# A change to a kernel

A Trainium2 kernel in raw Bass. Each change is traced through the code before it is run; then its result is given, and at the end why.

## The kernel

This version passes the check below. Parts that the changes do not touch are left out, as marked.

~~~python
from contextlib import ExitStack
import math
import concourse.bass as bass
from concourse import mybir
F32 = mybir.dt.float32
BF16 = mybir.dt.bfloat16
I16 = mybir.dt.int16
I32 = mybir.dt.int32
U32 = mybir.dt.uint32
ALU = mybir.AluOpType
ACT = mybir.ActivationFunctionType
X = mybir.AxisListType.X
P = 128
TILES = 14
# ... lines 15 to 20 stand in the diff
PAIR_RING = 4
TOP16 = (1 << 15) - 1
NEG_SLOPE, LN_EPS, DEN_EPS = 0.2, 1e-5, 1e-16
# ... lines 24 to 27 left out
def sizes(N, E):
    chunks = -(-E // CHUNK)
# ... lines 30 to 34 left out
class At:
    def __init__(self, k, mul, off):
        self.k, self.mul, self.off = k, mul, off
    def number(self, lead=0):
        return self.k * self.mul + (self.off + lead)
    def slot(self, lead=0, ring=None):
        return (self.off + lead) % (ring or self.mul)
    def landed(self, dmas, lead=0, ring=None):
        ring = ring or self.mul
        return self.k * (16 * dmas * (self.mul // ring)) + 16 * dmas * ((self.off + lead) // ring + 1)
class Ticks:
    def __init__(self, sem, names, back):
        self.sem, self.names, self.back, self.at = sem, names.split(), back, 0
        assert len(set(self.names)) == len(self.names)
    def mark(self, name, ins):
        assert self.names[self.at % len(self.names)] == name, (name, self.names[self.at % len(self.names)])
        self.at += 1
        ins.then_inc(self.sem, 1)
    def value(self, name, at, lead=0):
        n = len(self.names)
        return at.k * (n * at.mul) + ((at.off + lead + self.back) * n + self.names.index(name) + 1)
    def wait(self, eng, name, at, lead=0):
        eng.wait_ge(self.sem, self.value(name, at, lead))
    def skip(self, eng, names, at):
        i = self.names.index(names[0])
        assert self.names[i:i + len(names)] == list(names) and self.at % len(self.names) == i
        eng.wait_ge(self.sem, self.value(names[0], at) - 1)
        eng.sem_inc(self.sem, len(names))
        self.at += len(names)
    def credit(self, eng, ahead=(), rounds=0):
        full = self.back - (rounds or bool(ahead))
        self.at = self.names.index(ahead[0]) if ahead else 0
        eng.sem_inc(self.sem, len(self.names) * full + self.at)
    def rest(self, eng, ahead, then=None):
        n, a = self.names.index(then[0]) if then else len(self.names), self.at
        assert self.names[a - len(ahead):a] == list(ahead)
        if a < n:
            eng.wait_ge(self.sem, len(self.names) * (self.back - 1) + a)
            eng.sem_inc(self.sem, n - a)
        self.at = n if then else 0
def build(nc, x, src_t, dst, W, att_src, att_dst, g_bias, g_gamma, g_beta, Wr, br, W1, b1, W2, b2,
          f_gamma, f_beta, out, N, E):
    D = x.shape[1]
    H, C = att_src.shape
    NE, _, F = W1.shape
    KD, KF = D // P, F // P
    chunks, STEPS, BLOCKS, GROUPS = sizes(N, E)
    HC1 = H * (C + 1)
    ONE, AS, AD = HC1, HC1 + 1, HC1 + 1 + H
    TW = AD + H
    R5 = 1 + H
    SR = R5 * TILES
    SHIFT, HAS = HC1, HC1 + H
    AW = HAS + 1
    SCHED = 256
# ... lines 90 to 99 left out
    with ExitStack() as ctx:
        def sb(name, shape, dt=F32):
            return ctx.enter_context(nc.sbuf_tensor(name, shape, dt))
        def sem(name):
            return ctx.enter_context(nc.semaphore(name))
# ... lines 105 to 110 stand in the diff
        iota_col = sb("iota_col", [P, 1])
        ones = sb("ones", [P, P])
        eps = sb("eps", [P, 1])
# ... lines 114 to 116 left out
        wx = sb("wx", [P, KD, D + 2 * H])
# ... lines 118 to 120 left out
        y1 = sb("y1", [P, PAIR_RING, 2, 2])
# ... lines 122 to 129 left out
        step_tab = sb("step_tab", [1, 2, SCHED], I32)
# ... lines 131 to 133 left out
        turn = sb("turn", [1, 3])
        idx = [sb(f"idx{i}", [P, TILES], I32) for i in range(RING)]
        dst_s = sb("dst_s", [SR, 2, P], I16)
# ... lines 137 to 142 stand in the diff
        oh_b = sb("oh_b", [P, TILES, P], BF16)
        ohT = sb("ohT", [P, 2, TILES, P + 2], BF16)
        wcur = sb("wcur", [P, 2, 2])
        node = sb("node", [P, 2])
        sel = sb("sel", [P, RING])
        mask = sb("mask", [P, RING])
        newseg = sb("newseg", [SR, 2, P + 1])
        pen = sb("pen", [SR, 2, P])
        asrc = sb("asrc", [P, SR])
# ... lines 152 to 166 left out
        we = sb("we", [P, TILES, H])
        acc = sb("acc", [P, AW])
        carry = sb("carry", [1, AW])
        r_t = sb("r_t", [1, 1])
        r_m = sb("r_m", [1, 2, H])
        r_d = sb("r_d", [1, 2 * H])
# ... lines 173 to 181 left out
        ln2 = sb("ln2", [P, 4])
# ... lines 183 to 196 left out
        ft = sb("ft", [P, QB])
        fv = sb("fv", [P, QB])
        fh = sb("fh", [P, QB])
# ... lines 200 to 205 stand in the diff
            return flat[:, at:at + math.prod(shape)].rearrange(
                f"p ({' '.join(names)}) -> p {' '.join(names)}", **dict(zip(names, shape)))
        n_in, n_row, n_xT = PAIR_RING * 2 * D, PAIR_RING * 2 * TW, 4 * KD * P
        x_in = part(flat_msg, 0, PAIR_RING, 2, D)
        row_out = part(flat_msg, n_in, PAIR_RING, 2, TW)
        xT = part(flat_msg, n_in + n_row, 2, 2, KD, P)
        w_att = part(flat_msg, n_in + n_row + n_xT, KD, 2, D)
        hT = part(flat_msg, 0, 2 * KF, GROUP)
        fxn = part(flat_msg, 2 * TILES * HC1 - 2 * QB * D, 2, QB, D)
        assert 2 * TILES * HC1 - 2 * QB * D >= max(TILES * HC1, 2 * KF * GROUP)
# ... lines 216 to 221 stand in the diff
        w2_sb = part(flat_rows, slot_size + n_w, 2, KF, D)
        fo = part(flat_rows, slot_size + 2 * n_w, 2, QB, D)
        fxT = part(flat_rows, 3 * slot_size, 2, KD, GROUP)
# ... lines 225 to 234 left out
        s_dst16 = sem("s_dst16")
        s_first_idx = sem("s_first_idx")
        s_idx = [sem(f"s_idx{i}") for i in range(RING)]
# ... lines 238 to 243 stand in the diff
        s_fb1 = sem("s_fb1")
        s_fw2 = sem("s_fw2")
        s_fx = [sem(f"s_fx{i}") for i in range(3)]
        s_stored = sem("s_stored")
        s_const = sem("s_const")
        s_pool = sem("s_pool")
# ... lines 250 to 252 left out
        s_nested = sem("s_nested")
        s_granted = sem("s_granted")
        s_dve_held = sem("s_dve_held")
        s_sp_held = sem("s_sp_held")
        s_turn = sem("s_turn")
        p1_pe = Ticks(sem("p1_pe"), "T* R0 R1", 4)
        p1_dve = Ticks(sem("p1_dve"), "xT* stats* mv*", 4)
        p1_act = Ticks(sem("p1_act"), "row0 lg0 row1 lg1 ln* rstd*", 4)
# ... lines 261 to 272 stand in the diff
        ROOT = "v vh seed sq0 t0 r0 sq1 t1 r1 sq2 t2 rstd".split()
        DVE3_A = ["st", "mv"] + ROOT + ["xn", "xT"]
        ROOT2 = [n + "'" for n in ROOT]
        HID = [f"h{i}" for i in range(2 * KF)]
        dve3 = Ticks(sem("dve3"), " ".join(DVE3_A) + " res b2 st2 mv2 " + " ".join(ROOT2) + " gam normed out", 2)
        act3 = Ticks(sem("act3"), " ".join(HID), 2)
        pe3 = Ticks(sem("pe3"), " ".join(HID) + " half xT out", 2)
        sp3 = Ticks(sem("sp3"), "stored", 3)
# ... lines 281 to 283 left out
        psS = bank[5]
        psT, psR, psM = bank[0][0:SR, 0:P], bank[0][:, P:P + SR], bank[0][:, P + SR:P + 4 * SR]
        psO = [bank[i][:, :].bitcast(BF16)[:, 0:TILES // 2 * P] for i in (1, 2)]
# ... lines 287 to 292 stand in the diff
        psY = [bank[i][:, :].rearrange("p (q d) -> p q d", d=D) for i in (6, 7)]
        N_ATT = 3
# ... lines 295 to 307 left out
        def head_cols(ap):
            return ap.rearrange("p (h c) -> p h c", h=H)
        def over(ap, n):
            return ap.unsqueeze(len(ap.shape)).to_broadcast([*ap.shape, n])
# ... lines 312 to 332 stand in the diff
        @block.sync
        def _(sp):
            sp.dma_start(wx[:, :, 0:D], W.rearrange("(k p) n -> p k n", p=P)).then_inc(s_w, 16)
# ... lines 336 to 351 left out
            sp.dma_start(wide, dst[0:P * EP].rearrange("(p e) -> p e", p=P)).then_inc(s_wide, 16)
# ... lines 353 to 367 left out
            def load_edges(at):
                slot = at.slot(1)
                c = sp.value_load(step_tab[0:1, 1, bass.ds(at.number(5), 1)], min_val=0, max_val=chunks - 1)
                sp.dma_start(idx[slot][:, :], src_t[bass.ds(c * P, P), :]).then_inc(s_idx[slot], 16)
            def load_dst(slot, c):
                sp.dma_start(dst_s[:, slot, :], dst16.rearrange("(t o e) -> t o e", o=1, e=P)
                             [bass.ds(c * TILES, TILES), :, :].to_broadcast([TILES, R5, P])).then_inc(s_dst[slot], 16)
                sp.dma_start(dst_b[:, slot, :], dst16.rearrange("(a e) -> a e", e=CHUNK)
                             [bass.ds(c, 1), :].to_broadcast([P, CHUNK])).then_inc(s_dst[slot], 16)
            def load_window(at, lead):
                slot = at.slot(lead)
# ... lines 379 to 388 stand in the diff
                    dve2.wait(sp, "ohT^", at)
                    hold(sp, s_sp_held)
                    load_dst(at.slot(0, 2), sp.value_load(step_tab[0:1, 1, bass.ds(at.number(4), 1)],
                                                          min_val=0, max_val=chunks - 1))
                if prev and at.off > 1:
                    sp.wait_ge(s_mid, at.k * (16 * RING) + 16 * (at.off - 1))
                    hold(sp, s_sp_held)
                sp2.skip(sp, ["stored"], at)
                if prev:
                    dve2.wait(sp, "xmid", at)
                    hold(sp, s_sp_held)
                    w = sp.value_load(step_tab[0:1, 0, bass.ds(at.number(-1), 1)], min_val=0, max_val=N)
# ... lines 401 to 407 stand in the diff
            sp.dma_start(dst16[0:P * EP].rearrange("(p e) -> p e", p=P), narrow).then_inc(s_dst16, 16)
            pairs(SCHED_AT[1], PAIRS // PAIR_RING * PAIR_RING)
            for at in each_pair(PAIRS // PAIR_RING * PAIR_RING, PAIRS):
                pair(at, False)
            total = steps_to_run(sp)
# ... lines 413 to 417 left out
                sp.wait_ge(s_tab[j], 16 * (len(range(j, PAIRS, PAIR_RING)) + 1))
                sp.wait_ge(s_x[j], 16 * len(range(j, LOADED, PAIR_RING)))
# ... lines 420 to 425 stand in the diff
                sp.dma_start(fx[:, at.slot(lead), :, :],
                             x_mid[bass.ds(at.number(lead) * GROUP, GROUP), :].rearrange("(q p) d -> p q d", p=P))\
                  .then_inc(s_fx[at.slot(lead)], 16)
            dve2.wait(sp, MSGS[-1], last, -2)
            hold(sp, s_sp_held)
            act2.wait(sp, "msgs", last, -2)
# ... lines 432 to 436 left out
            for slot in range(RING):
                for sem_, n in ((s_idx, (total + (RING + RING - 1 - slot)) // RING * 16),
                                (s_win, (total + (2 + RING - 1 - slot)) // RING * 32)):
                    sp.wait_ge(sem_[slot], n)
# ... lines 441 to 446 stand in the diff
            for i, e in enumerate(picked):
                sp.dma_start(w1_sb[:, i, :, :],
                             W1[bass.ds(e, 1), :, :].rearrange("o (k p) f -> p (o k) f", p=P)).then_inc(s_fw1[i], 16)
                sp.dma_start(b1_sb[:, i, :], b1[bass.ds(e, 1), :].rearrange("o (k p) -> p (o k)", p=P),
                             allow_slow_non_contiguous=True).then_inc(s_fb1, 16)
            for i, e in enumerate(picked):
                sp.dma_start(w2_sb[:, i, :, :],
                             W2[bass.ds(e, 1), :, :].rearrange("o (k p) f -> p (o k) f", p=P)).then_inc(s_fw2, 16)
                sp.dma_start(b2_sb[:, i, :], b2[bass.ds(e, 1), :].to_broadcast([P, D])).then_inc(s_fw2, 16)
            sp.wait_ge(s_mid, total * 16)
# ... lines 457 to 481 left out
        def _(pool):
# ... lines 483 to 485 left out
            pool.memset(eps[:, :], LN_EPS).then_inc(s_const, 1)
            pool.memset(zeros[:, :], 0.0).then_inc(s_const, 1)
            pool.memset(ident[:, :], 0.0).then_inc(s_const, 1)
# ... lines 489 to 491 left out
            pool.memset(row_out[:, :, :, :], 1.0).then_inc(s_pool, 1)
            pool.memset(newseg[:, :, :], 1.0).then_inc(s_pool, 1)
            pool.memset(acc[:, :], 1.0).then_inc(s_pool, 1)
            pool.memset(carry[:, :], 0.0).then_inc(s_pool, 1)
# ... lines 496 to 517 stand in the diff
                hold(pool, s_granted)
                dve2.wait(pool, MSGS[-1], at, -3)
                hold(pool, s_granted)
                if at.off > -1:
                    pool.wait_ge(s_turn, at.k * (2 * RING) + 2 * (at.off + 1))
# ... lines 523 to 529 stand in the diff
                    pool.indirect_dma_start(rows[:, slot, t, :], None, table,
                                            bass.IndirectOffsetOnAxis(ap=idx[slot][:, t:t + 1], axis=0),
                                            bounds_check=None, oob_is_err=False).then_inc(s_rows[slot], 16)
            walk(pool, total, gather)
            last = behind(total)[0]
            act2.wait(pool, "msgs", last, -3)
# ... lines 536 to 542 stand in the diff
            pe.wait_ge(s_const, 6)
            pe.wait_ge(s_w, 16)
            for k in range(KD):
                pe.matmul(psW[:, 0:D], ones[:, :], wx[:, k, 0:D], start=(k == 0), stop=(k == KD - 1))
            p1_pe.credit(pe, ahead=["T*"])
            def transpose_pair(at, lead):
                pe.wait_ge(s_x[at.slot(lead)], at.landed(1, lead))
                p1_dve.wait(pe, "xT*", at, lead - 3)
                for b in range(2):
                    for k in range(KD):
                        mm = pe.transpose(psX[(at.off + lead) % 2][:, b, k, :],
# ... lines 554 to 558 left out
            for k in range(KD):
                mm = pe.matmul(psW[:, D:], ones[:, :], wx[:, k, D:], start=(k == 0), stop=(k == KD - 1))
            mm.then_inc(s_once, 1)
            pe.wait_ge(s_setup, N_WX)
            def pair(at, more):
# ... lines 564 to 567 left out
                p1_dve.wait(pe, "xT*", at, -1)
                for b in range(2):
                    p1_act.wait(pe, ("lg0", "lg1")[b], at, -2)
                    for k in range(KD):
                        mm = pe.matmul(psH[at.off % 2 * 2 + b], xT[:, at.off % 2, b, k, :], wx[:, k, :],
# ... lines 573 to 584 left out
            for i in range(2):
                for half in range(2):
                    mm = pe.matmul(psS[:, i * SCHED + half * P:i * SCHED + (half + 1) * P], ones[:, :], s_diag[:, i, half, :],
                                   start=True, stop=True)
            mm.then_inc(s_once, 1)
            pairs(SCHED_AT[1], PAIRS // PAIR_RING * PAIR_RING)
            for at in each_pair(PAIRS // PAIR_RING * PAIR_RING, PAIRS):
                pair(at, at.number() < PAIRS - 1)
            p1_act.wait(pe, "lg1", each_pair(PAIRS - 1, PAIRS)[0])
# ... lines 594 to 604 stand in the diff
                            act2.wait(pe, "msgs0", at, lead)
                        elif t == TILES - ACT_TILES // 2:
                            act2.wait(pe, "msgs", at, lead)
                        elif t % 2 == 0 and t // 2 < len(MSGS):
                            dve2.wait(pe, MSGS[t // 2], at, lead)
                        mm = pe.matmul(psA, oh[:, of, t, :], msg[:, of, t, :], start=(t == 0), stop=(t == TILES - 1))
                    pe2.mark(name, mm)
                if ahead:
                    dve2.wait(pe, "LAST_LO*", at)
                    act2.wait(pe, "oh_b*", at)
                    for t in range(TILES):
                        mm = pe.matmul(psM[:, t * 3 * R5:(t + 1) * 3 * R5], oh_b[:, t, :],
# ... lines 617 to 620 left out
                if prev:
                    sums(range(EARLY, TILES), q, -1, "agg")
                else:
                    pe2.skip(pe, ["agg"], at)
# ... lines 625 to 630 stand in the diff
                    act2.wait(pe, "oh*", at)
                    for t in range(TILES):
                        ps, c = psO[2 * t // TILES], t % (TILES // 2) * P
# ... lines 634 to 640 stand in the diff
                        mm = pe.matmul(psE[:, t * 6 * H:(t + 1) * 6 * H], ohT[:, q, t, 0:P],
                                       adsh_p[:, :, :].rearrange("p a r -> p (a r)"), start=True, stop=True)
                    pe2.mark("expand*", mm)
                else:
                    pe2.skip(pe, ["expand*"], at)
                if own:
                    act2.wait(pe, "acc", at)
# ... lines 648 to 650 left out
                if prev:
                    act2.wait(pe, "lhs", at)
                    dve2.wait(pe, "mv_m", at, -1)
                    pe2.mark("router", pe.matmul(psZ, m_lhs[:, s:s + 1], x_o[:, s, 0:D + 1], start=False, stop=False,
# ... lines 655 to 660 stand in the diff
            walk(pe, total, step)
            last, over_last = behind(total)
            step(last, -2, 0)
            step(over_last, -2, -1)
            pe3.credit(pe, ahead=["xT"])
            def transpose_rows(at, lead):
                dve3.wait(pe, "xn", at, lead - 1)
                dve3.wait(pe, "xT", at, lead - 2)
                for k in range(KD):
                    for q in range(QB):
                        mm = pe.transpose(psF[k][:, q * P:(q + 1) * P],
                                          fxn[:, at.slot(lead), q, k * P:(k + 1) * P], ident[:, :])
                pe3.mark("xT", mm)
            def group(at):
                dve3.wait(pe, "xT", at, -1)
                for f in range(2 * KF):
# ... lines 677 to 682 left out
                    for k in range(KD):
                        mm = pe.matmul(u, w1_sb[:, e, k, fk * P:(fk + 1) * P], fxT[:, at.slot(), k, :],
# ... lines 685 to 688 left out
                for q in range(QB):
# ... lines 690 to 692 left out
                    for f in range(2 * KF):
# ... lines 694 to 696 left out
                        mm = pe.matmul(psY[q // 2][:, q % 2, :], hT[:, f, q * P:(q + 1) * P], w2_sb[:, e, fk, :],
                                       start=(f == 0), stop=(f == 2 * KF - 1))
                pe3.mark("out", mm)
            def last_group(at):
                n = QL * P
                dve3.wait(pe, "xT", at, -1)
                for f in range(2 * KF):
# ... lines 704 to 706 left out
                    for k in range(KD):
                        mm = pe.matmul(psU[f % len(psU)][:, 0:n], w1_sb[:, e, k, fk * P:(fk + 1) * P],
# ... lines 709 to 712 left out
                for q in range(QL):
                    for f in range(2 * KF):
# ... lines 715 to 717 left out
                        mm = pe.matmul(psY[q // 2][:, q % 2, :], hT[:, f, q * P:(q + 1) * P], w2_sb[:, e, fk, :],
# ... lines 719 to 722 left out
            fin_act.wait(pe, "lhs", fin)
# ... lines 724 to 726 left out
            for k in range(KD):
                mm = pe.matmul(bank[3][:, k:k + 1], zrow[0:1, k * P:(k + 1) * P], ones[0:1, 0:1], start=True, stop=True)
            mm.then_inc(s_once, 1)
            pe.wait_ge(s_setup, N_MEAN + 1)
            pe.wait_ge(s_fwr, 64)
            for k in range(KD):
                mm = pe.matmul(bank[4][0:1, 0:NE], zcol[:, k:k + 1], wr_sb[:, k, :], start=(k == 0), stop=(k == KD - 1))
            mm.then_inc(s_once, 1)
            pe.wait_ge(s_setup, N_TOP)
            pe.matmul(bank[5][:, 0:2], ones[0:1, :], rt[0:1, WTOP, 0:2], start=True, stop=True).then_inc(s_once, 1)
            pe.wait_ge(s_setup, N_TOP + 1)
            with pe.Fori(0, (GROUPS - 1) // 2) as k:
                for j in range(2):
                    group(At(k, 2, j))
            last_group(At(0, 2, GROUPS - 1))
        @block.scalar
# ... lines 743 to 754 stand in the diff
                p1_act.mark("ln*", act.activation(y1[:, s, :, 0], mv1[:, s, :, 1], ACT.Ln, bias=eps[:, 0:1]))
                p1_act.wait(act, "ln*", at, lead - 1)
                p1_act.mark("rstd*", act.activation(y1[:, s, :, 1], y1[:, s, :, 0], ACT.Exp, scale=-0.5))
# ... lines 758 to 773 left out
            with act.Fori(0, PAIRS // PAIR_RING) as k:
                for j in range(PAIR_RING):
# ... lines 776 to 786 stand in the diff
                        ins = act.activation(to[:, i * half:(i + 1) * half, :],
                                             psO[i].rearrange("p (t n) -> p t n", n=P), ACT.Copy)
                    return ins
                def messages(tiles, name):
                    for t in tiles:
                        for h in range(H):
                            ins = act.activation(head_cols(msg[:, s, t, :])[:, h, :],
                                                 head_cols(rows[:, at.slot(), t, 0:HC1])[:, h, :], ACT.Copy,
                                                 scale=we[:, t, h:h + 1])
                    act2.mark(name, ins)
                middle = TILES - ACT_TILES // 2
                if ahead:
                    pe2.wait(act, "turned^", at, -1)
                    pe2.wait(act, "nodemax*", at, -1)
# ... lines 801 to 803 left out
                if own:
                    dve2.wait(act, "DMIN", at)
# ... lines 806 to 809 left out
                if before:
                    pe2.wait(act, "carry", at, -1)
# ... lines 812 to 814 left out
                if own:
                    act2.wait(act, "we_act", at)
                    messages(range(TILES - ACT_TILES, middle), "msgs0")
# ... lines 818 to 824 stand in the diff
                else:
                    act2.skip(act, ["asrc^"], at)
                if own:
# ... lines 828 to 830 left out
                if prev:
                    dve2.wait(act, "r_d", at)
                    act2.mark("rexp", act.activation(r_f[:, :], r_d[:, :], ACT.Exp))
                    pe2.wait(act, "agg", at)
                    dve2.wait(act, "num3", at, -1)
                    pe2.wait(act, "carry", at, -1)
                    act2.mark("acc", act.activation(acc[:, 0:HC1], psA, ACT.Copy))
                    act2.wait(act, "rexp", at)
                    act2.wait(act, "carry", at)
                    for h in range(H):
                        ins = act.activation(head_cols(r_c[:, :])[:, h, :], head_cols(carry[:, 0:HC1])[:, h, :],
                                             ACT.Copy, scale=r_f[:, h:h + 1])
                    act2.mark("carried", ins)
                else:
                    act2.skip(act, ["rexp", "acc", "carried"], at)
                if ahead:
                    pe2.wait(act, "agg", at)
# ... lines 848 to 853 stand in the diff
                    dve2.wait(act, "mv_m", at, -1)
                    act2.mark("ln2", act.activation(ln2[:, 2:3], x_o[:, s, D + 1:D + 2], ACT.Ln, bias=eps[:, 0:1]))
                    act2.wait(act, "ln2", at)
                    act2.mark("y2", act.activation(ln2[:, 3:4], ln2[:, 2:3], ACT.Exp, scale=-0.5))
                    act2.wait(act, "y2", at)
                    pe2.wait(act, "router", at, -1)
                    act2.mark("lhs", act.activation(m_lhs[:, s:s + 1], mask[:, at.slot(-2):at.slot(-2) + 1], ACT.Copy,
                                                    scale=ln2[:, 3:4]))
                    dve2.wait(act, "mv", at)
                    act2.mark("ln1", act.activation(ln2[:, 0:1], mv2[:, 1:2], ACT.Ln, bias=eps[:, 0:1]))
                    act2.wait(act, "ln1", at)
# ... lines 865 to 871 left out
            dve2.wait(act, "mv_m", over_last)
            fin_act.mark("ln2", act.activation(ln2[:, 2:3], x_o[:, 0, D + 1:D + 2], ACT.Ln, bias=eps[:, 0:1]))
            fin_act.wait(act, "ln2", fin)
            fin_act.mark("y2", act.activation(ln2[:, 3:4], ln2[:, 2:3], ACT.Exp, scale=-0.5))
            fin_act.wait(act, "y2", fin)
            pe2.wait(act, "router", over_last)
            fin_act.mark("lhs", act.activation(m_lhs[:, 0:1], mask[:, 2:3], ACT.Copy, scale=ln2[:, 3:4]))
            for n in N_EXP:
                act.wait_ge(s_setup, n)
                act.activation(rt[:, 13, :], rt[:, 14, :], ACT.Exp).then_inc(s_exp, 1)
            act3.credit(act)
            def group(at, n):
                for f in range(2 * KF):
# ... lines 885 to 888 left out
                    act3.mark(HID[f], act.activation(hT[:, f, 0:n], psU[f % len(psU)][:, 0:n], ACT.Gelu,
                                                     bias=b1_sb[:, e, fk:fk + 1]))
# ... lines 891 to 896 left out
        def _(dve):
# ... lines 898 to 902 left out
            def prepare(at, lead):
# ... lines 904 to 908 left out
                for b in range(2):
                    ins = dve.bn_stats(st1[:, s, b, :], x_in[:, s, b, :])
# ... lines 911 to 914 left out
                for b in range(2):
                    ins = dve.bn_aggr(mv1[:, s, b, :], st1[:, s, b, :])
# ... lines 917 to 994 left out
            with dve.Fori(SCHED_AT[1] // PAIR_RING + 1, PAIRS // PAIR_RING) as k:
                for j in range(PAIR_RING):
                    prepare(At(k, PAIR_RING, j), 1)
            for p in range(PAIRS // PAIR_RING * PAIR_RING, PAIRS - 1):
                prepare_next(p)
# ... lines 1000 to 1010 stand in the diff
                    if on:
                        dve2.mark(name, make())
                    else:
                        dve2.skip(dve, [name], at)
# ... lines 1015 to 1020 left out
                def message(name):
                    t = 2 * MSGS.index(name)
                    mark(own, name, lambda: dve.tensor_tensor(
# ... lines 1024 to 1029 stand in the diff
                    pe2.wait(dve, "expand*", at, -1)
                mark(own, "EDGE_V", lambda: dve.tensor_reduce(
                    edge_v[:, :, :], psE.rearrange("p (t a r) -> p t r a", a=3, r=2 * H), X, ALU.add))
# ... lines 1033 to 1041 left out
                pe2.wait(dve, "carry", at, -2)
# ... lines 1043 to 1045 left out
                act2.wait(dve, "we_act", at, -1)
                mark(own, "D", lambda: dve.tensor_tensor(le[:, :, :], ze[:, :, :], edge_v[:, :, H:], ALU.subtract))
                act2.wait(dve, "lhs", at, -1)
# ... lines 1049 to 1052 left out
                if ahead:
                    pe2.wait(dve, "lastT^", at, -1)
                    pe2.wait(dve, "nodemax*", at, -1)
# ... lines 1056 to 1061 left out
                if own:
                    act2.wait(dve, "we", at)
                    pe2.wait(dve, "agg", at, -1)
                for name in MSGS[:4]:
                    message(name)
                if prev:
                    act2.wait(dve, "carry", at)
# ... lines 1069 to 1072 left out
                mark(prev, "r_sc", lambda: dve.tensor_scalar(r_sc, carry[:, SHIFT:HAS], r_t[:, 0:1], None, ALU.add))
                if far:
                    dve.wait_ge(s_dst[s], at.landed(2, 2, 2))
# ... lines 1076 to 1078 left out
                mark(prev, "r_mn", lambda: dve.tensor_tensor(r_mn, r_sc, adsh[0:1, q4, H:], ALU.max))
                done("wcur^")
                mark(far, "node^", lambda: dve.tensor_tensor(node[:, s:s + 1], iota_col[:, :], wcur[:, s, 0:1], ALU.add))
                done("r_mn")
                mark(prev, "r_d1", lambda: dve.tensor_tensor(r_d[:, 0:H], r_sc, r_mn, ALU.subtract))
# ... lines 1084 to 1089 stand in the diff
                    node_v[:, :, :], psM.rearrange("p (t a r) -> p t r a", a=3, r=R5), X, ALU.add))
                if far:
                    pe2.wait(dve, "lastT^", at, -1)
# ... lines 1093 to 1101 left out
                if far:
                    pe2.wait(dve, "expand*", at, -1)
                    pe2.wait(dve, "turned^", at, -2)
                    done("node^")
                mark(far, "ohT0^", lambda: one_hots(0))
                done("MTILE*")
                mark(ahead, "MNODE*", lambda: dve.tensor_reduce(
                    mnode[:, :], mtile[:, :, :].rearrange("p t h -> p h t"), X, ALU.max))
# ... lines 1110 to 1115 stand in the diff
                done("MAXSELF*")
                mark(ahead, "ZN*", lambda: dve.tensor_tensor(zn[:, :], mnode[:, :], tab_w[:, n4, AD:TW], ALU.add))
                if prev:
                    act2.wait(dve, "acc", at)
# ... lines 1120 to 1137 left out
                if prev:
                    act2.wait(dve, "carried", at)
# ... lines 1140 to 1145 left out
                if prev:
                    act2.wait(dve, "wself", at)
# ... lines 1148 to 1189 left out
            def normalise(at, at3, lead):
# ... lines 1191 to 1193 left out
                for q in range(QB):
                    ins = dve.tensor_scalar(fxn[:, s, q, :], fx[:, at3.slot(lead), q, :], fmv[:, q, 0:1],
                                            ft[:, q:q + 1], ALU.subtract, ALU.mult)
                dve3.mark("xn", ins)
            def move_transposed(at, lead):
                s = at.slot(lead)
                pe3.wait(dve, "xT", at, lead - 1)
                for k in range(KD):
                    ins = dve.tensor_copy(fxT[:, s, k, :], psF[k])
                dve3.mark("xT", ins)
            def rstd_of(at, lead, names, rows_of, n_q):
                def own(name):
                    dve3.wait(dve, name, at, lead)
                for q in range(n_q):
                    ins = dve.bn_stats(fst[:, q, :], rows_of(q))
# ... lines 1209 to 1211 left out
                for q in range(n_q):
                    ins = dve.bn_aggr(fmv[:, q, :], fst[:, q, :])
# ... lines 1214 to 1229 left out
            def group(at, at3, n_q, more):
                s = at.slot()
                y = fo[:, s, 0:n_q, :]
                def own(name):
# ... lines 1234 to 1316 left out
def kernel(**inputs):
# ... lines 1318 to 1320 left out
    N, E = inputs["x"].shape[0], inputs["src"].shape[0]
    chunks, _, blocks, _ = sizes(N, E)
    padded = chunks * CHUNK
    host = {k: _np.ascontiguousarray(v) for k, v in inputs.items()}
    rows = _np.zeros(((blocks + ROWS_RING - 1) * P, host["x"].shape[1]), host["x"].dtype)
# ... lines 1326 to 1333 left out
    arrays.update((k, host[k]) for k in _WEIGHTS)
# ... lines 1335 to 1345 left out
~~~

## The check

Each version is built for the chip and then run in the instruction-level simulator with its race detector on. The run must end, and the outputs must be finite and agree with the reference within bounds. A version can fail by a data race, a semaphore race, a deadlock, NaN or inf, wrong values, a read of memory that it has not written, or a refusal by the build. The simulator fills memory that was never written with NaN and refuses most reads of bytes that still belong to an earlier tile.

## Change 1, to the kernel above

~~~diff
--- before.py
+++ after.py
@@ -15,6 +15,8 @@
 EARLY = 10
 ACT_TILES = 4
 CHUNK = TILES * P
+GATHERS = TILES - 1
+X_FIRST = 2 * GATHERS
 WALK = 6
 RING = 4
 ROWS_RING = 4
@@ -105,6 +107,7 @@
         bank = [ctx.enter_context(nc.psum_tensor(f"bank{i}", [P, 512], F32)) for i in range(8)]
         table = nc.dram_tensor("table", [BLOCKS * P, TW], F32, kind="Internal").ap()
         dst16 = nc.dram_tensor("dst16", [chunks * CHUNK], I16, kind="Internal").ap()
+        x_src = nc.dram_tensor("x_src", [chunks * P, D], F32, kind="Internal").ap()
         x_mid = nc.dram_tensor("x_mid", [XO_ROWS, D], F32, kind="Internal").ap()
         ident = sb("ident", [P, P])
         ident_b = sb("ident_b", [P, P], BF16)
@@ -137,6 +140,11 @@
         dst_b = sb("dst_b", [P, 2, CHUNK], I16)
         tab_w = sb("tab_w", [P, RING, TW])
         x_w = sb("x_w", [P, RING, D])
+        xe = sb("xe", [P, 2, D])
+        xeT = sb("xeT", [P, KD, P])
+        xst = sb("xst", [P, 6])
+        xmv = sb("xmv", [P, 2])
+        xln = sb("xln", [P, 2])
         rows = sb("rows", [P, RING, TILES, TW])
         msg = sb("msg", [P, 2, TILES, HC1])
         oh = sb("oh", [P, 2, TILES, P])
@@ -200,6 +208,7 @@
         fq = sb("fq", [P, QB])
         flat_msg = msg[:, :, :, :].rearrange("p a t c -> p (a t c)")
         flat_rows = rows[:, :, :, :].rearrange("p a t c -> p (a t c)")
+        flat_oh = oh[:, :, :, :].rearrange("p a t n -> p (a t n)")
         def part(flat, at, *shape):
             names = "abcd"[:len(shape)]
             assert at + math.prod(shape) <= flat.shape[1]
@@ -216,6 +225,9 @@
         slot_size, n_w = TILES * TW, 2 * KD * F
         EP = chunks * TILES
         wide = flat_rows[:, 0:EP].bitcast(I32)
+        x_idx = flat_oh[:, 0:EP].bitcast(I32)
+        assert 2 * EP <= GATHERS * TW
+        x_parts = [slice(i, min(i + GATHERS, chunks)) for i in range(0, chunks, GATHERS)]
         narrow = flat_rows[:, EP:2 * EP].bitcast(I16)[:, 0:EP]
         fx = part(flat_rows, 0, 3, QB, D)
         w1_sb = part(flat_rows, slot_size, 2, KD, F)
@@ -238,6 +250,10 @@
         s_dst = [sem(f"s_dst{i}") for i in range(2)]
         s_rows = [sem(f"s_rows{i}") for i in range(RING)]
         s_win = [sem(f"s_win{i}") for i in range(RING)]
+        s_xidx = [sem(f"s_xidx{i}") for i in range(2)]
+        s_xrow = [sem(f"s_xrow{i}") for i in range(RING - 1)]
+        s_xsrc = [sem(f"s_xsrc{i}") for i in range(RING - 1)]
+        s_xe = [sem(f"s_xe{i}") for i in range(2)]
         s_mid = sem("s_mid")
         s_fwr = sem("s_fwr")
         s_fw1 = [sem(f"s_fw1_{i}") for i in range(2)]
@@ -261,12 +277,12 @@
         MSGS = [f"msg{i}" for i in range((TILES - ACT_TILES) // 2)]
         dve2 = Ticks(sem("dve2"), """
             EDGE_V self_z ZE self_l LE SEL* D MASK* DMIN LAST_HI* LAST_R* LAST_MID* LAST_LO* msg0 msg1 msg2 msg3 r_t msg4
-            wcur^ r_sc newseg^ r_mn node^ r_d1 r_d pen^ NODE_V* RUNMAX^ NOHAS* LASTMAX^ MTILE* ohT0^ MNODE* AD* MAXSELF* ohT^ ZN*
+            wcur^ r_sc newseg^ r_mn node^ r_d1 r_d pen^ xstat NODE_V* RUNMAX^ NOHAS* LASTMAX^ MTILE* ohT0^ MNODE* AD* xvar MAXSELF* ohT^ ZN*
             accshift SHIFT* mergedshift HI* self_d REST* MID* merged0 merged1 LO* merged2 merged3 num0 num1 num2 num3 den rden
             biased0 biased1 biased2 biased3 st mv gam normed xmid st_m mv_m""", 6)
         FIRST_ROW = 6
-        act2 = Ticks(sem("act2"), """oh_b* we we_act carry msgs0 asrc^ msgs rexp acc carried oh* wself ln2 y2 lhs ln1 y1""", 6)
-        pe2 = Ticks(sem("pe2"), "nodemax* agg lT^ lastT^ turned^ expand* half router carry", 6)
+        act2 = Ticks(sem("act2"), """oh_b* we we_act carry msgs0 asrc^ msgs rexp acc carried oh* xrow xT xln xrstd wself ln2 y2 lhs ln1 y1""", 6)
+        pe2 = Ticks(sem("pe2"), "nodemax* agg lT^ xrow xT lastT^ turned^ expand* half router carry", 6)
         sp2 = Ticks(sem("sp2"), "stored", 6)
         fin = At(0, 1, 0)
         fin_act = Ticks(sem("fin_act"), "ln2 y2 lhs", 0)
@@ -287,6 +303,8 @@
         psE = bank[3][:, 0:3 * 2 * H * TILES]
         psA = bank[4][:, 0:HC1]
         psC, psZ = bank[5][0:1, 0:AW], bank[7][0:1, 0:D + 1]
+        psXT = [bank[5][:, 320:320 + P], bank[6][:, 328:328 + P]]
+        psXR = bank[6][:, 64:64 + D + H]
         psV = bank[6][:, 0:TILES * H].rearrange("p (t h) -> p t h", h=H)
         psF = [bank[i][:, :] for i in (0, 1)]
         psU = [bank[i][:, :] for i in (2, 3, 4, 5)]
@@ -312,21 +330,25 @@
         def hold(eng, counted):
             eng.sem_inc(counted, 1)
         def walk(eng, total, step, long=False):
-            for j in range(-2, 2):
-                step(At(0, RING, j), -j, 2)
+            for j in range(-4, 2):
+                step(At(0, RING, j), -j, 5)
             with eng.Fori(0, (STEPS - 3) // RING, WALK) as far:
                 with eng.If(far * RING + 3 < total):
                     with nc.Fori(far, far + WALK, engines=[eng.engine], hint_back_edge=long) as k:
                         with eng.If(k * RING + 3 < total):
                             for j in range(2, 2 + RING):
-                                step(At(k, RING, j), -2, 2)
+                                step(At(k, RING, j), -2, 5)
                     hold(eng, s_nested)
         def among(lo, hi):
-            return [lo <= lag <= hi for lag in (-2, -1, 0, 1, 2)]
+            return [lo <= lag <= hi for lag in (-2, -1, 0, 1, 2, 3, 4, 5)]
         def behind(total):
             return At(total // RING, RING, 2), At(total // RING, RING, 3)
         def each_pair(begin, end):
             return [At(p // PAIR_RING, PAIR_RING, p % PAIR_RING) for p in range(begin, end)]
+        def stored_x(eng):
+            for i in range(RING - 1):
+                eng.wait_ge(s_xsrc[i], 16 * len(x_parts[i::RING - 1]))
+                hold(eng, s_nested)
         def steps_to_run(eng):
             eng.wait_ge(s_setup, N_SETUP)
             return eng.value_load(tot_i[0:1, 0:1], min_val=3, max_val=STEPS)
@@ -379,10 +401,19 @@
                 w = sp.value_load(step_tab[0:1, 0, bass.ds(at.number(lead), 1)], min_val=0, max_val=N)
                 sp.dma_start(tab_w[:, slot, :], table[bass.ds(w, P), :]).then_inc(s_win[slot], 16)
                 sp.dma_start(x_w[:, slot, :], x[bass.ds(w, P), :]).then_inc(s_win[slot], 16)
+            def load_x(slot, c):
+                sp.dma_start(xe[:, slot, :], x_src[bass.ds(c * P, P), :]).then_inc(s_xe[slot], 16)
             def step(at, lo, hi):
-                before, prev, own, ahead, far = among(lo, hi)
+                before, prev, own, ahead, far, to_row, to_turn, to_load = among(lo, hi)
+                if to_load:
+                    dve2.wait(sp, "xstat", at, -1)
+                    hold(sp, s_sp_held)
+                    pe2.wait(sp, "xT", at, -1)
+                    hold(sp, s_sp_held)
+                    load_x(at.slot(5, 2), sp.value_load(step_tab[0:1, 1, bass.ds(at.number(5), 1)],
+                                                        min_val=0, max_val=chunks - 1))
                 if ahead:
-                    sp.wait_ge(s_rows[at.slot(1)], at.landed(TILES, 1))
+                    sp.wait_ge(s_rows[at.slot(1)], at.landed(GATHERS, 1))
                     hold(sp, s_sp_held)
                     load_edges(at)
                 if far:
@@ -401,7 +432,7 @@
                     sp.dma_start(x_mid[bass.ds(w, P), :], x_o[:, at.slot(-1, 2), 0:D]).then_inc(s_mid, 16)
                     if ahead:
                         load_window(at, 3)
-            sp2.credit(sp, rounds=2)
+            sp2.credit(sp, rounds=4)
             pairs(0, SCHED_AT[1])
             sp.wait_ge(s_narrow, 1)
             hold(sp, s_sp_held)
@@ -420,6 +451,8 @@
             sp.wait_ge(s_pad, 16 * (len(pads) - PAIR_RING))
             for j in range(RING):
                 load_window(At(0, RING, 0), j)
+            stored_x(sp)
+            load_x(0, sp.value_load(step_tab[0:1, 1, 0:1], min_val=0, max_val=chunks - 1))
             walk(sp, total, step)
             last, over_last = behind(total)
             def load_group(at, lead):
@@ -441,6 +474,8 @@
                     hold(sp, s_sp_held)
             for slot in range(2):
                 sp.wait_ge(s_dst[slot], (total + (2 + 2 - slot)) // 2 * 32)
+                hold(sp, s_sp_held)
+                sp.wait_ge(s_xe[slot], (total + (3 + 2 - slot)) // 2 * 16)
                 hold(sp, s_sp_held)
             sp.wait_ge(s_setup, N_TOP)
             picked = [sp.value_load(top_ii[0:1, i:i + 1], min_val=0, max_val=NE - 1) for i in range(2)]
@@ -496,22 +531,51 @@
             pool.memset(mask[:, :], 0.0).then_inc(s_pool, 1)
             pool.memset(x_o[:, :, :], 0.0).then_inc(s_pool, 1)
             pool.memset(turn[:, :], 0.0)
+            pool.memset(rows[:, :, GATHERS, :], 1.0).then_inc(s_pool, 1)
+            def gather_x(i):
+                slot, part = i % (RING - 1), x_parts[i]
+                if i >= RING - 1:
+                    pool.wait_ge(s_xsrc[slot], 16 * (i // (RING - 1)))
+                    hold(pool, s_granted)
+                for c in range(part.start, part.stop):
+                    pool.indirect_dma_start(flat_rows[:, bass.ds((slot + 1) * slot_size + (c - part.start) * D, D)], None, x,
+                                            bass.IndirectOffsetOnAxis(ap=x_idx[:, c * TILES + GATHERS:(c + 1) * TILES], axis=0),
+                                            bounds_check=None, oob_is_err=False).then_inc(s_xrow[slot], 16)
+            def store_x(i):
+                slot, part = i % (RING - 1), x_parts[i]
+                pool.wait_ge(s_xrow[slot], 16 * sum(p.stop - p.start for p in x_parts[slot:i + 1:RING - 1]))
+                hold(pool, s_granted)
+                pool.dma_start(x_src.rearrange("(q i) d -> q (i d)", i=chunks)[:, part.start * D:part.stop * D],
+                               flat_rows[:, bass.ds((slot + 1) * slot_size, (part.stop - part.start) * D)])                    .then_inc(s_xsrc[slot], 16)
+            pool.wait_ge(s_xidx[0], 16)
+            gather_x(0)
+            gather_x(1)
+            store_x(0)
             pool.wait_ge(s_wide, 16)
             pool.tensor_scalar(narrow, wide, float(TOP16), None, ALU.min).then_inc(s_narrow, 1)
+            pool.wait_ge(s_xidx[1], 16)
+            for i in range(2, len(x_parts) - 1):
+                gather_x(i)
+                store_x(i - 1)
             total = steps_to_run(pool)
             for j in range(RING):
                 c = pool.value_load(step_tab[0:1, 1, j:j + 1], min_val=0, max_val=chunks - 1)
                 pool.dma_start(idx[j][:, :], src_t[bass.ds(c * P, P), :]).then_inc(s_first_idx, 16)
+            gather_x(len(x_parts) - 1)
+            store_x(len(x_parts) - 2)
             pool.wait_ge(s_first_idx, 16 * RING)
             for j in range(RING):
                 pool.sem_inc(s_idx[j], 16)
             for j in range(PAIR_RING):
                 pool.wait_ge(s_tab[j], 16 * (len(range(j, PAIRS, PAIR_RING)) + 1))
             pool.wait_ge(s_dst16, 16)
+            store_x(len(x_parts) - 1)
             def gather(at, lo, hi):
                 slot = at.slot(1)
                 if not among(lo, hi)[3]:
                     return
+                if at.off + 1 == 1:
+                    stored_x(pool)
                 pool.wait_ge(s_idx[slot], at.landed(1, 1))
                 hold(pool, s_granted)
                 act2.wait(pool, "msgs", at, -3)
@@ -523,7 +587,7 @@
                     hold(pool, s_granted)
                 pe2.wait(pool, "expand*", at, -3)
                 pool.tensor_tensor(turn[:, 0:1], turn[:, 2:3], turn[:, 2:3], ALU.add).then_inc(s_turn, 1)
-                for t in range(TILES):
+                for t in range(GATHERS):
                     if t == FIRST_ROW:
                         pe2.wait(pool, "lT^", at, -2)
                         pool.tensor_tensor(turn[:, 1:2], turn[:, 2:3], turn[:, 2:3], ALU.add).then_inc(s_turn, 1)
@@ -536,7 +600,7 @@
             hold(pool, s_granted)
             dve2.wait(pool, MSGS[-1], last, -3)
             hold(pool, s_granted)
-            for t in range(TILES):
+            for t in range(GATHERS):
                 pool.dma_start(spare[0:1, t:t + 1], src_t[0:1, t:t + 1]).then_inc(s_rows[RING - 1], 16)
         @block.tensor
         def _(pe):
@@ -594,11 +658,11 @@
             pe.matmul(bank[7][0:1, 0:D], zeros[:, 0:1], zeros[:, :], start=True, stop=False, skip_group_check=True)
             pe.matmul(bank[7][0:1, D:D + 1], zeros[:, 0:1], zeros[:, 0:1], start=False, stop=False,
                       skip_group_check=True)
-            pe2.credit(pe, rounds=2)
+            pe2.credit(pe, rounds=4)
             total = steps_to_run(pe)
             def step(at, lo, hi):
                 s, q = at.slot(0, 2), at.slot(-1, 2)
-                before, prev, own, ahead, far = among(lo, hi)
+                before, prev, own, ahead, far, to_row, to_turn, to_load = among(lo, hi)
                 def sums(tiles, of, lead, name):
                     for t in tiles:
                         if t == TILES - ACT_TILES:
@@ -625,6 +689,27 @@
                 if far:
                     act2.wait(pe, "asrc^", at)
                     pe2.mark("lT^", pe.matmul(psT, asrc[:, :], ident[:, :], start=True, stop=True))
+                else:
+                    pe2.skip(pe, ["lT^"], at)
+                if to_row:
+                    dve2.wait(pe, MSGS[-1], at)
+                    act2.wait(pe, "xT", at, -1)
+                    for k in range(KD):
+                        mm = pe.matmul(psXR, xeT[:, k, :], wx[:, k, 0:D + H], start=(k == 0), stop=(k == KD - 1))
+                    pe2.mark("xrow", mm)
+                else:
+                    pe2.skip(pe, ["xrow"], at)
+                if to_turn:
+                    pe.wait_ge(s_xe[at.slot(4, 2)], at.landed(1, 4, 2))
+                    dve2.wait(pe, MSGS[-1], at)
+                    act2.wait(pe, "carry", at)
+                    act2.wait(pe, "xT", at, -1)
+                    for k in range(KD):
+                        mm = pe.transpose(psXT[k], xe[:, at.slot(4, 2), k * P:(k + 1) * P], ident[:, :])
+                    pe2.mark("xT", mm)
+                else:
+                    pe2.skip(pe, ["xT"], at)
+                if far:
                     dve2.wait(pe, "LASTMAX^", at)
                     pe2.mark("lastT^", pe.matmul(psR, lastmax[:, :], ident[0:SR, 0:SR], start=True, stop=True))
                     dve2.wait(pe, "ohT^", at)
@@ -634,7 +719,7 @@
                         mm = pe.transpose(ps[:, c:c + P], ohT[:, s, t, 0:P], ident_b[:, :])
                     pe2.mark("turned^", mm)
                 else:
-                    pe2.skip(pe, ["lT^", "lastT^", "turned^"], at)
+                    pe2.skip(pe, ["lastT^", "turned^"], at)
                 if ahead:
                     dve2.wait(pe, "LO*", at)
                     for t in range(TILES):
@@ -655,6 +740,7 @@
                                                  skip_group_check=True))
                     dve2.wait(pe, "merged3", at)
                     act2.wait(pe, "carry", at)
+                    act2.wait(pe, "xT", at)
                     pe2.mark("carry", pe.matmul(psC, sel[:, at.slot(-1):at.slot(-1) + 1], acc[:, :], start=True, stop=True))
                 else:
                     pe2.skip(pe, ["router", "carry"], at)
@@ -743,12 +829,16 @@
         def _(act):
             for i, v in enumerate((att_src, att_dst)):
                 act.dma_start(att[:, i, :], v.rearrange("(a h) c -> a (h c)", a=1).to_broadcast([P, D])).then_inc(s_att, 16)
+            cut = X_FIRST * TILES
+            for i, c in enumerate((slice(0, cut), slice(cut, EP))):
+                act.dma_start(x_idx[:, c], src_t[0:chunks * P, :].rearrange("(q i) t -> q (i t)", i=chunks)[:, c])\
+                   .then_inc(s_xidx[i], 16)
             act.preload_act_table_set("natural_log_exp_and_others")
             p1_act.credit(act, ahead=["ln*", "rstd*"])
             act.wait_ge(s_const, 6)
             for i, (r, n) in enumerate(pads):
                 act.dma_start(x_mid[r:r + n, :], zeros[0:n, :]).then_inc(s_tab[i] if i < PAIR_RING else s_pad, 16)
-            act.wait_ge(s_pool, 6)
+            act.wait_ge(s_pool, 7)
             def pair_rstd(at, lead):
                 s = at.slot(lead)
                 p1_dve.wait(act, "mv*", at, lead - 1)
@@ -776,11 +866,12 @@
                     pair(At(k, PAIR_RING, j), True)
             for at in each_pair(PAIRS // PAIR_RING * PAIR_RING, PAIRS):
                 pair(at, at.number() < PAIRS - 1)
-            act2.credit(act, rounds=2)
+            act2.credit(act, rounds=4)
+            stored_x(act)
             total = steps_to_run(act)
             def step(at, lo, hi):
                 s, q = at.slot(0, 2), at.slot(-1, 2)
-                before, prev, own, ahead, far = among(lo, hi)
+                before, prev, own, ahead, far, to_row, to_turn, to_load = among(lo, hi)
                 def copy_one_hots(to):
                     half = TILES // 2
                     for i in range(2):
@@ -818,7 +909,8 @@
                 else:
                     act2.skip(act, ["msgs0"], at)
                 if far:
-                    act.wait_ge(s_rows[at.slot(2)], at.landed(TILES, 2))
+                    act.wait_ge(s_rows[at.slot(2)], at.landed(GATHERS, 2))
+                    act2.wait(act, "xrow", at, -1)
                     pe2.wait(act, "lT^", at, -1)
                     act2.mark("asrc^", act.activation(asrc[:, :].rearrange("p (t r) -> p t r", r=R5),
                                                       rows[:, at.slot(2), :, ONE:AD], ACT.Copy))
@@ -848,6 +940,26 @@
                     act2.mark("oh*", copy_one_hots(oh[:, q, :, :]))
                 else:
                     act2.skip(act, ["oh*"], at)
+                if to_row:
+                    row13 = rows[:, at.slot(3), GATHERS, :]
+                    pe2.wait(act, "xT", at)
+                    act2.wait(act, "xrstd", at, -1)
+                    act.activation(head_cols(row13[:, 0:HC1])[:, :, 0:C], head_cols(psXR[:, 0:D]), ACT.Copy,
+                                   scale=xln[:, 1:2])
+                    act2.mark("xrow", act.activation(row13[:, AS:AD], psXR[:, D:D + H], ACT.Copy, scale=xln[:, 1:2]))
+                else:
+                    act2.skip(act, ["xrow"], at)
+                if to_turn:
+                    pe2.wait(act, "xT", at)
+                    for k in range(KD):
+                        ins = act.activation(xeT[:, k, :], psXT[k], ACT.Copy)
+                    act2.mark("xT", ins)
+                    dve2.wait(act, "xvar", at)
+                    act2.mark("xln", act.activation(xln[:, 0:1], xmv[:, 1:2], ACT.Ln, bias=eps[:, 0:1]))
+                    act2.wait(act, "xln", at)
+                    act2.mark("xrstd", act.activation(xln[:, 1:2], xln[:, 0:1], ACT.Exp, scale=-0.5))
+                else:
+                    act2.skip(act, ["xT", "xln", "xrstd"], at)
                 if prev:
                     dve2.wait(act, "self_d", at)
                     act2.mark("wself", act.activation(ws[:, :], zs[:, :], ACT.Exp))
@@ -1000,11 +1112,11 @@
             dve.wait_ge(s_aff, 48)
             total = steps_to_run(dve)
             link(dve.tensor_copy(ident_b[:, :], ident[:, :]))
-            dve2.credit(dve, rounds=2)
+            dve2.credit(dve, rounds=4)
             def step(at, lo, hi):
                 s, q = at.slot(0, 2), at.slot(-1, 2)
                 s4, q4, n4 = at.slot(), at.slot(-1), at.slot(1)
-                before, prev, own, ahead, far = among(lo, hi)
+                before, prev, own, ahead, far, to_row, to_turn, to_load = among(lo, hi)
                 def done(name, lead=0):
                     dve2.wait(dve, name, at, lead)
                 def mark(on, name, make):
@@ -1024,6 +1136,24 @@
                         msg[:, s, t:t + 2, :].rearrange("p t (h c) -> p t h c", h=H),
                         rows[:, s4, t:t + 2, 0:HC1].rearrange("p t (h c) -> p t h c", h=H),
                         over(psV[:, t:t + 2, :], C + 1), ALU.mult))
+                def row_stats():
+                    if to_turn:
+                        dve.wait_ge(s_xe[at.slot(4, 2)], at.landed(1, 4, 2))
+                    mark(to_turn, "xstat", lambda: dve.bn_stats(xst[:, :], xe[:, at.slot(4, 2), :]))
+                def row_variance():
+                    done("xstat")
+                    hold(dve, s_dve_held)
+                    act2.wait(dve, "xln", at, -1)
+                    hold(dve, s_dve_held)
+                    mark(to_turn, "xvar", lambda: dve.bn_aggr(xmv[:, :], xst[:, :]))
+                if lo > 2:
+                    i, j = dve2.names.index("xstat"), dve2.names.index("xvar")
+                    dve2.skip(dve, dve2.names[:i], at)
+                    row_stats()
+                    dve2.skip(dve, dve2.names[i + 1:j], at)
+                    row_variance()
+                    dve2.skip(dve, dve2.names[j + 1:], at)
+                    return
                 r_sc, r_mn = r_m[:, 0, :], r_m[:, 1, :]
                 pr, part = psR.rearrange("p (t r) -> p t r", r=R5), [last_p[:, :, i, :] for i in range(3)]
                 if own:
@@ -1084,6 +1214,7 @@
                 mark(prev, "r_d", lambda: dve.tensor_tensor(r_d[:, H:], adsh[0:1, q4, H:], r_mn, ALU.subtract))
                 done("newseg^")
                 mark(far, "pen^", lambda: dve.tensor_scalar(pen[:, s, :], newseg[:, s, 0:P], -BIG, None, ALU.mult))
+                row_stats()
                 if ahead or far:
                     pe2.wait(dve, "lT^", at)
                 mark(ahead, "NODE_V*", lambda: dve.tensor_reduce(
@@ -1110,6 +1241,7 @@
                 if ahead:
                     dve.wait_ge(s_win[n4], at.landed(2, 1))
                 mark(ahead, "AD*", lambda: dve.tensor_copy(adsh[:, n4, 0:H], tab_w[:, n4, AD:TW]))
+                row_variance()
                 done("MNODE*")
                 mark(ahead, "MAXSELF*", lambda: dve.tensor_tensor(mnode[:, :], mnode[:, :], tab_w[:, n4, AS:AD], ALU.max))
                 mark(far, "ohT^", lambda: one_hots(1))
~~~

### Trace

1. Hunks in order.
 - Constants GATHERS = 13 and X_FIRST = 26.
 - DRAM `x_src`; SBUF `xe`, `xeT`, `xst`, `xmv`, `xln`.
 - `x_idx` laid over `oh`; staging laid over `rows`.
 - Semaphores s_xidx, s_xrow, s_xsrc, s_xe.
 - New tick names in dve2, act2 and pe2.
 - psXT in banks 5 and 6, psXR in bank 6.
 - `walk` starts at -4 and `among` gains lags 3, 4, 5.
 - SP gains `load_x`. Pool gathers 13 rows per step and builds x_src.
 - PE gains xrow/xT, Act gains xrow/xT/xln/xrstd, DVE gains xstat/xvar.

2. Credits. `credit(..., rounds=4)` gives 2 full rounds of back = 6. At off = -4, `value` is (-4+6)*n + i + 1, so step -4 starts exactly at 2n. The earliest look-back, step -5, asks for less than 2n and is met. Lags: j = -4 gives lo = 4, so to_turn and to_load are on; j = -3 adds to_row; j = -2 adds far. The tail steps have hi = 0 and -1, so all three are off.

3. Tick order. In DVE, `row_stats()` follows "pen^" and `row_variance()` follows "AD*", as in the names. The `lo > 2` return skips `names[:i]`, marks xstat, skips the middle, marks xvar and skips the rest, so the asserts in `skip` hold. In PE, lT^, xrow, xT, lastT^ match, and the else branches skip the same names. In Act, oh*, xrow, xT, xln, xrstd, wself match.

4. xe ring. The initial `load_x(0, ...)` brings number 0; step -4 loads number 1 into slot 1; step j loads j+5. The reader at step j uses j+4. `landed(1, 4, 2)` gives 16 at -4, 16 at -3 and 32 at -2; per k it adds 32, two loads per slot. Is slot (j+5)%2 free? It held j+3, read at step j-1; `dve2.wait(sp, "xstat", at, -1)` and `pe2.wait(sp, "xT", at, -1)` close that. At the end, numbers 0..total+3 have been loaded. With total = 4m+3, slot 0 has 2m+4 loads and slot 1 has 2m+3; the drain formulas give the same.

5. x_src contents. x_idx partition q holds rows q*chunks+i of src_t. Column i*14+13 is that row's last edge, and the store view "(q i) d -> q (i d)" puts its x row at row q*chunks+i. A load of rows c*P..c*P+127 therefore matches `idx` column 13 of chunk c. The widths agree.

6. Staging reuse. Slots 1..3 take at most 13*D words, below 13*TW, so row 13 with its memset 1.0 is untouched; `wide` and `narrow` stay under `2 * EP <= GATHERS * TW`. `gather_x` waits for s_xsrc of part i-3, and `store_x` waits for the full gather count of its slot, so no partial sum of DMA increments can meet it. With three parts, the loop range(2, 2) is empty and the tail does gather 2, store 1, store 2. With only two parts, part 1 would be gathered twice; E is not printed, so that case cannot be decided and does not carry the verdict.

7. Do real uses overwrite the staging early? Pool step -1 gathers number 0 into slot 0, which s_dst16 covers. Step 0 gathers number 1 into slot 1, and `if at.off + 1 == 1: stored_x(pool)` precedes it. `oh` is written by `copy_one_hots` on Act, and `stored_x(act)` stands before Act's walk. A finished store implies that its gather finished reading x_idx. SP's read of x_src follows `stored_x(sp)`.

8. Row 13. Act xrow at step j writes number j+3, into the slot of number j-1. Its readers include Act's own messages (tiles 10 to 13) at j-1 and asrc^ at j-3, both earlier in Act's order than the `xrstd` of step j-1, for which xrow waits (`act2.wait(act, "xrstd", at, -1)`). DVE messages cover tiles 0 to 9 only. asrc^ at j reads number j+2, written at j-1, and waits `act2.wait(act, "xrow", at, -1)`. The memset is covered by `act.wait_ge(s_pool, 7)`: the earlier six plus this one.

9. xeT and xln. PE xrow waits for Act xT at -1. Act rewrites xeT only after PE xT of this step, which comes after xrow on PE, whose matmuls complete in order per the Trainium skill's TensorE page. xln[:, 1] is used by xrow before Exp overwrites it, and `act2.wait(act, "xln", at)` before Exp covers that use; the `xrstd` wait makes its value visible. xmv is protected by the `xln` wait in `row_variance`, and xvar's read of xst by `done("xstat")`.

10. Banks. The Trainium skill's PSUM page says two engines on one bank and quadrant at once are an error, even at other columns. psV appears to have H = 4: 14*4 = 56 < 64. psXR then ends at 324, below 328, and psXT ends at 456.
 - Bank 6: PE xrow and xT wait for DVE's last message of the step and Act's xT of the previous one. Act reads after PE xT. The next psV write is assumed to be Act's later "we" (its line is left out); Act program order covers it.
 - Bank 5: could psC collide with psXT[0]? PE xT waits for Act "carry" at this step, and PE carry waits for `act2.wait(pe, "xT", at)`. Both directions are closed.
 - has_written: each new group ends before the next opens, and psC is a single start/stop matmul.

11. Cycles. PE xrow needs msg4, which DVE issues before its own wait on lT^, and PE issues lT^ before xrow. PE xT needs Act carry of this step, early in Act's list, and Act xT of the last step. Act xln needs xvar of this step; xvar needs NODE_V* and so lT^, already issued, and xln of the last step. LASTMAX^ does not need lastT^ of its own step. DVE xstat at j needs SP's load at j-1, which needs work of j-2. No ring closes. Pool's waits for step -4 are now real steps, but of Pool's own work they need only what Pool issued before its walk, the x_src stores among it.

12. Counts and tail. SP, Act and the spare DMAs all use GATHERS. The last row 13 write is number total+1, slot 0 at word 13*TW; with QB = 4 and D = 256, fx ends at 3072, below 3497. w1 and w2 load after `s_setup, N_TOP`.

13. Operands. Transposes are fp32 into fp32 PSUM, 260 output columns fit a bank, the Act copies with a [P, 1] scale are legal, and GpSimd touches no PSUM. The new SBUF is about 3 KiB; the total cannot be formed.

14. Weighing. No fault follows from the printed lines. The riskiest new access is psXT[0] beside psC in bank 5, closed by `act2.wait(pe, "carry", at)` and `act2.wait(pe, "xT", at)`. What remains is the unseen sizes and left-out bank users. The forecast is a pass.

Verdict before the run: it passes the check (chance of passing: 77 in 100).

### Result

The version passed the check. It also gave the right result on a Trainium2 chip.

## Why change 1 passed

A near version failed with a data race:

~~~text
PsumBankConflict: PSUM bank conflict (core 0): Activation READ(bank6) and the earlier PE WRITE(bank6) both use PSUM bank 6, partitions 0-31, and nothing orders them: the earlier instruction is PE instruction #418 and engine Activation is only synchronized with PE instructions through #416.
Prior Instruction I-3170 :  PE Matmult out=[dt.float32@bank6_set+328:[[512, 128], [1, 128]]] in=[dt.float32@ident_set:[[128, 128], [1, 128]], dt.float32@xe_set+384:[[512, 128], [1, 128]]] start_tensor_calc=True stop_tensor_calc=True is_transpose=True tile_size=(128, 128) tile_position=(0, 0)  update:S[pe2]++1
[cut]
~~~

From that version to this one:

~~~diff
--- before.py
+++ after.py
@@ -943,5 +943,5 @@
                 if to_row:
                     row13 = rows[:, at.slot(3), GATHERS, :]
-                    pe2.wait(act, "xrow", at)
+                    pe2.wait(act, "xT", at)
                     act2.wait(act, "xrstd", at, -1)
                     act.activation(head_cols(row13[:, 0:HC1])[:, :, 0:C], head_cols(psXR[:, 0:D]), ACT.Copy,
~~~

The fragile place is bank 6. It holds `psXR` (columns 64 on) and `psXT[1]` (columns 328 on). PE issues the xrow matmuls and then, in the same step, the xT transposes, whose second one writes `psXT[1]`. Nothing makes PE hold that transpose until Act has read `psXR`: its Act waits are only `carry` and the previous step's `xT`. So Act has to come after the transposes, and `pe2.wait(act, "xT", at)` before the two `psXR` copies does that.

The near version waited there for `"xrow"`. Its message fits: the earlier write is a transpose to bank 6 at +328 from `xe_set+384`, that is slot 1, k = 1. It is PE #418, while Act is ordered only through #416, likely the last xrow matmul. The refused read is likely one of the two `psXR` copies, since the message cuts off the second instruction.

The columns are disjoint, but the deciding rule, from the Trainium skill's PSUM page and enforced by the message, goes by bank and quadrant. PE's next bank 6 write waits for Act's `xT`, which follows the copies in Act's FIFO. This version ran correctly on the chip; no chip run of the near version is shown.

The trace in hindsight. Step 10 decided it: "Act reads after PE xT" is the order that the near version lacked, though the wait line was not quoted there and step 14 ranked bank 5 as the riskier place. Recounted: 64 + 256 + 4 = 324, 328 + 128 = 456, 13*269 = 3497, 3*4*256 = 3072, with H, QB and D inferred. Step 10's psV writer rested on a left-out line, and step 12's sizes were inferred. The result settles, for the tested sizes, step 6's two-part doubt and step 13's unformed space total.

To carry over. When a change puts two matmul results into one PSUM bank at different columns, check that a reader of the first also waits for the second, or that the second write waits for that reader.
